# Second-half schedule of the vector engine in the last trips: order of gate, down-projection add, normalisation and low-part split, and the share of the pre-FFN normalisation between the scalar and vector engines

A Trainium2 kernel in raw Bass, reviewed for correctness before it was run.

## The reference

~~~python
import numpy as np
import jax
import jax.numpy as jnp
def _softmax(x, axis=-1):
    return jax.nn.softmax(x, axis=axis)
def _gelu(x):
    return jax.nn.gelu(x, approximate=True)
def _silu(x):
    return jax.nn.silu(x)
def _sigmoid(x):
    return jax.nn.sigmoid(x)
def _layernorm(x, axis=-1, eps=1e-05):
    m = jnp.mean(x, axis=axis, keepdims=True)
    v = jnp.var(x, axis=axis, keepdims=True)
    return (x - m) / jnp.sqrt(v + eps)
def _scatter_add(tgt, idx, src, axis=0):
    return tgt.at[idx].add(src)
def _segment_sum(src, seg, n):
    return jax.ops.segment_sum(src, seg, n)
kernel_name = 'mk_decoder_preln_d1_seqx_r8_b1c0e4'
def setup_inputs(seed: int=0):
    np.random.seed(seed)
    _w = jnp.asarray
    def _rec_inputs():
        import jax
        import jax.numpy as jnp
        _rk = jax.random.key(seed)
        x = 7.22e-05 + 1 * jax.random.normal(jax.random.fold_in(_rk, 1), (16, 128, 256), jnp.float32)
        _lenS = 128 - jax.random.randint(jax.random.fold_in(_rk, 7), (16,), 0, max(1, 128 // 4) + 1, jnp.int32)
        _lenS2 = 128 - jax.random.randint(jax.random.fold_in(_rk, 8), (16,), 0, max(1, 128 // 4) + 1, jnp.int32)
        _ctx_2048P = jax.random.normal(jax.random.fold_in(_rk, 11), (16, 16, 256), jnp.float32)
        _ctx_2048c = jax.random.dirichlet(jax.random.fold_in(_rk, 511), 0.3 * jnp.ones((16,), jnp.float32), (16, 128))
        _ctx_2048t = jnp.einsum('bsk,bkd->bsd', _ctx_2048c, _ctx_2048P)
        _ctx_2048t = _ctx_2048t * jax.lax.rsqrt(jnp.mean(jnp.square(_ctx_2048t)) + 1e-12) * 0.953939
        ctx_2048 = 4.13588e-05 + 0.999923 * (_ctx_2048t + 0.3 * jax.random.normal(jax.random.fold_in(_rk, 611), (16, 128, 256), jnp.float32))
        return (x, ctx_2048)
    x, ctx_2048 = _rec_inputs()
    def _L0_attn_setup():
        import jax, jax.numpy as jnp
        import numpy as np
        D_MODEL = 256
        N_HEADS = 16
        D_HEAD = D_MODEL // N_HEADS
        WINDOW = 64
        SCALE = D_HEAD ** (-0.5)
        key = jax.random.key(seed)
        ks = jax.random.split(key, 5)
        B, S = (2, 512)
        x = jax.random.normal(ks[0], (B, S, D_MODEL), dtype=jnp.float32)
        W_qkv = jax.random.normal(ks[1], (D_MODEL, 3 * D_MODEL), dtype=jnp.float32) * D_MODEL ** (-0.5)
        b_qkv = jax.random.normal(ks[2], (3 * D_MODEL,), dtype=jnp.float32) * 0.02
        W_out = jax.random.normal(ks[3], (D_MODEL, D_MODEL), dtype=jnp.float32) * D_MODEL ** (-0.5)
        b_out = jax.random.normal(ks[4], (D_MODEL,), dtype=jnp.float32) * 0.02
        return {'x': x, 'W_qkv': W_qkv, 'b_qkv': b_qkv, 'W_out': W_out, 'b_out': b_out}
    _L0_attn_all = _L0_attn_setup()
    _L0_attn_in = {k: v for k, v in _L0_attn_all.items() if k in ('W_qkv', 'b_qkv', 'W_out', 'b_out')}
    del _L0_attn_all
    def _L0_xattn_setup():
        import jax, jax.numpy as jnp
        import numpy as np
        B, S, DIM, HD = (4, 128, 256, 128)
        H = DIM // HD
        GN_EPS = 0.001
        def _decay_masks(n_heads, seq_len):
            gam = 1.0 - 2.0 ** (-5.0 - jnp.arange(n_heads, dtype=jnp.float32))
            idx = jnp.arange(seq_len, dtype=jnp.float32)
            expo = idx[None, :] - idx[:, None]
            D = jnp.where(expo[None, :, :] <= 0, gam[:, None, None] ** expo[None, :, :], 0.0)
            return D / jnp.sqrt(D.sum(axis=-1))[:, None, :]
        key = jax.random.key(seed)
        ks = jax.random.split(key, 8)
        x = jax.random.normal(ks[0], (B, S, DIM), dtype=jnp.float32)
        k = jax.random.normal(ks[1], (B, S, DIM), dtype=jnp.float32)
        v = jax.random.normal(ks[2], (B, S, DIM), dtype=jnp.float32)
        Wh = jax.random.normal(ks[3], (H, HD, HD), dtype=jnp.float32) / np.sqrt(HD)
        wg_w = jax.random.normal(ks[4], (DIM, DIM), dtype=jnp.float32) / np.sqrt(DIM)
        wo_w = jax.random.normal(ks[5], (DIM, DIM), dtype=jnp.float32) / np.sqrt(DIM)
        gn_gamma = jnp.ones((DIM,), dtype=jnp.float32)
        gn_beta = jnp.zeros((DIM,), dtype=jnp.float32)
        return {'x': x, 'k': k, 'v': v, 'Wh': Wh, 'wg_w': wg_w, 'wo_w': wo_w, 'gn_gamma': gn_gamma, 'gn_beta': gn_beta}
    _L0_xattn_all = _L0_xattn_setup()
    _L0_xattn_in = {k: v for k, v in _L0_xattn_all.items() if k in ('Wh', 'wg_w', 'wo_w', 'gn_gamma', 'gn_beta')}
    del _L0_xattn_all
    def _L0_ffn_setup():
        import jax, jax.numpy as jnp
        import numpy as np
        DIM = 256
        N_EXPERTS = 8
        TOP_K = 2
        key = jax.random.key(seed)
        ks = jax.random.split(key, 5)
        x = jax.random.normal(ks[0], (4, 512, DIM), dtype=jnp.float32)
        W_up = jax.random.normal(ks[1], (DIM, DIM), dtype=jnp.float32) * (1.0 / np.sqrt(DIM))
        W_down = jax.random.normal(ks[2], (DIM, DIM), dtype=jnp.float32) * (1.0 / np.sqrt(DIM))
        W_gate = jax.random.normal(ks[3], (N_EXPERTS, DIM), dtype=jnp.float32) * (1.0 / np.sqrt(DIM))
        W_expert = jax.random.normal(ks[4], (DIM, DIM), dtype=jnp.float32) * (1.0 / np.sqrt(DIM))
        return {'x': x, 'W_up': W_up, 'W_down': W_down, 'W_gate': W_gate, 'W_expert': W_expert}
    _L0_ffn_all = _L0_ffn_setup()
    _L0_ffn_in = {k: v for k, v in _L0_ffn_all.items() if k in ('W_up', 'W_down', 'W_gate', 'W_expert')}
    del _L0_ffn_all
    return {'x': x, 'ctx_2048': ctx_2048, 'L0_attn_W_qkv': _L0_attn_in['W_qkv'], 'L0_attn_b_qkv': _L0_attn_in['b_qkv'], 'L0_attn_W_out': _L0_attn_in['W_out'], 'L0_attn_b_out': _L0_attn_in['b_out'], 'L0_xattn_Wh': _L0_xattn_in['Wh'], 'L0_xattn_wg_w': _L0_xattn_in['wg_w'], 'L0_xattn_wo_w': _L0_xattn_in['wo_w'], 'L0_xattn_gn_gamma': _L0_xattn_in['gn_gamma'], 'L0_xattn_gn_beta': _L0_xattn_in['gn_beta'], 'L0_ffn_W_up': _L0_ffn_in['W_up'], 'L0_ffn_W_down': _L0_ffn_in['W_down'], 'L0_ffn_W_gate': _L0_ffn_in['W_gate'], 'L0_ffn_W_expert': _L0_ffn_in['W_expert']}
def reference(x, ctx_2048, L0_attn_W_qkv, L0_attn_b_qkv, L0_attn_W_out, L0_attn_b_out, L0_xattn_Wh, L0_xattn_wg_w, L0_xattn_wo_w, L0_xattn_gn_gamma, L0_xattn_gn_beta, L0_ffn_W_up, L0_ffn_W_down, L0_ffn_W_gate, L0_ffn_W_expert):
    import jax
    import jax.numpy as jnp
    def _L0_attn_ref(x, W_qkv, b_qkv, W_out, b_out):
        import jax, jax.numpy as jnp
        import numpy as np
        D_MODEL = 256
        N_HEADS = 16
        D_HEAD = D_MODEL // N_HEADS
        WINDOW = 64
        SCALE = D_HEAD ** (-0.5)
        B, S, D = x.shape
        nb = S // WINDOW
        qkv = x @ W_qkv + b_qkv
        q, k, v = jnp.split(qkv, 3, axis=-1)
        def to_blocks(t):
            return t.reshape(B, nb, WINDOW, N_HEADS, D_HEAD).transpose(0, 3, 1, 2, 4)
        q, k, v = (to_blocks(q), to_blocks(k), to_blocks(v))
        scores = jnp.einsum('bhnqd,bhnkd->bhnqk', q, k) * SCALE
        causal = jnp.tril(jnp.ones((WINDOW, WINDOW), dtype=bool))
        scores = jnp.where(causal, scores, -jnp.inf)
        attn = jax.nn.softmax(scores, axis=-1)
        out = jnp.einsum('bhnqk,bhnkd->bhnqd', attn, v)
        out = out.transpose(0, 2, 3, 1, 4).reshape(B, S, D)
        return out @ W_out + b_out
    def _L0_xattn_ref(x, k, v, Wh, wg_w, wo_w, gn_gamma, gn_beta):
        import jax, jax.numpy as jnp
        import numpy as np
        B, S, DIM, HD = (4, 128, 256, 128)
        H = DIM // HD
        GN_EPS = 0.001
        def _decay_masks(n_heads, seq_len):
            gam = 1.0 - 2.0 ** (-5.0 - jnp.arange(n_heads, dtype=jnp.float32))
            idx = jnp.arange(seq_len, dtype=jnp.float32)
            expo = idx[None, :] - idx[:, None]
            D = jnp.where(expo[None, :, :] <= 0, gam[:, None, None] ** expo[None, :, :], 0.0)
            return D / jnp.sqrt(D.sum(axis=-1))[:, None, :]
        b, s, dim = x.shape
        h, hd, _ = Wh.shape
        xh = x.reshape(b, s, h, hd)
        kh = k.reshape(b, s, h, hd)
        vh = v.reshape(b, s, h, hd)
        Q = jnp.einsum('bshd,hde->bshe', xh, Wh)
        K = jnp.einsum('bshd,hde->bshe', kh, Wh)
        V = jnp.einsum('bshd,hde->bshe', vh, Wh)
        scores = jnp.einsum('bshe,bthe->bhst', Q, K) / jnp.sqrt(jnp.float32(hd))
        Dn = _decay_masks(h, s)
        masked = scores * Dn[None, :, :, :]
        A = jnp.maximum(jnp.abs(masked.sum(axis=0)), 1.0)
        O = jnp.einsum('hst,bthe->bshe', A, V).reshape(b, s, dim)
        mu = O.mean(axis=-1, keepdims=True)
        var = O.var(axis=-1, keepdims=True)
        Y = (O - mu) / jnp.sqrt(var + GN_EPS) * gn_gamma + gn_beta
        W = jax.nn.relu(x @ wg_w)
        return W * Y @ wo_w
    def _L0_ffn_ref(x, W_up, W_down, W_gate, W_expert):
        import jax, jax.numpy as jnp
        import numpy as np
        DIM = 256
        N_EXPERTS = 8
        TOP_K = 2
        logits = jnp.einsum('bsd,ed->bse', x, W_gate)
        routing_weights, selected_experts = jax.lax.top_k(logits, TOP_K)
        shared_out = jnp.einsum('bsd,od->bso', jax.nn.relu(jnp.einsum('bsd,od->bso', x, W_up)), W_down)
        rw = jax.nn.softmax(routing_weights, axis=-1)
        expert_out = jnp.einsum('bsd,do->bso', x, W_expert)
        moe_out = jnp.sum(rw, axis=-1, keepdims=True) * expert_out
        return shared_out + moe_out
    x = x + _L0_attn_ref(_layernorm(x, axis=-1), L0_attn_W_qkv, L0_attn_b_qkv, L0_attn_W_out, L0_attn_b_out)
    x = x + _L0_xattn_ref(_layernorm(x, axis=-1), ctx_2048, ctx_2048, L0_xattn_Wh, L0_xattn_wg_w, L0_xattn_wo_w, L0_xattn_gn_gamma, L0_xattn_gn_beta)
    x = x + _L0_ffn_ref(_layernorm(x, axis=-1), L0_ffn_W_up, L0_ffn_W_down, L0_ffn_W_gate, L0_ffn_W_expert)
    return x
_drawn_inputs = setup_inputs
def setup_inputs(seed=0):
    import zlib
    import numpy as np
    out = dict(_drawn_inputs(seed))
    spreads = {'L0_xattn_gn_gamma': (1.0, 0.2), 'L0_xattn_gn_beta': (0.0, 0.1)}
    factors = {'L0_attn_b_out': 3.044, 'L0_ffn_W_gate': 8.0}
    for name, (base, spread) in spreads.items():
        noise = np.random.default_rng([zlib.crc32(name.encode()), seed]).standard_normal(out[name].shape)
        drawn = base * np.exp(spread * noise) if base else spread * noise
        out[name] = jnp.asarray(drawn.astype(out[name].dtype))
    for name, factor in factors.items():
        out[name] = (out[name] * factor).astype(out[name].dtype)
    return out
~~~

## The kernel before

This version passed the check below.

Parts that the change does not touch are left out, as marked.

~~~python
from contextlib import ExitStack
import concourse.bass as bass
from concourse import mybir
ALU = mybir.AluOpType
ACT = mybir.ActivationFunctionType
F32 = mybir.dt.float32
F32R = mybir.dt.float32r
BF16 = mybir.dt.bfloat16
AX_X = mybir.AxisListType.X
P = 128
LN_EPS = 1e-5
GN_EPS = 1e-3
WINDOW = 64
HEADS = 16
DH = 16
ATT_SCALE = float(DH) ** -0.5
def kernel_body(nc, x, ctx_in, first_in, w_qkv, const_in, weights_in, mask_in, out):
    B, S, D = x.shape
    KT = D // P
    TPC = 2
    NC = B // TPC
    TOK = TPC * P
    NW = S // WINDOW
    HPH = HEADS // KT
    PAIRS = HEADS // 2
    VW = DH + 1
    W2 = KT * D
    E = weights_in.shape[1] // KT - 6 * D
    W_EX = KT * (D + E)
    STEPS = NC - 2
    PART = (3 * W2 + W_EX) // STEPS
    assert S == P and D == 2 * P and NW == 2 and PART * STEPS == 3 * W2 + W_EX
    with ExitStack() as ctx:
        def sb(name, shape, dt=F32):
            return ctx.enter_context(nc.sbuf_tensor(name, shape, dt))
        def pb(name):
            return ctx.enter_context(nc.psum_tensor(name, [P, 512], F32))
        def sem(name):
            return ctx.enter_context(nc.semaphore(name))
# ... lines 40 to 77 left out
        def norm_set(m):
            return tuple(sb(f"{n}{m}", [P, TPC, w] if w else [P, TPC]) for n, w in
                         (("bn", 6), ("mv", 2), ("ve", 0), ("rs", 0), ("neg_mean", 0), ("shift", 0)))
        norm_o = norm_set("_o0"), norm_set("_o1")
# ... lines 82 to 151 left out
        def down_bank(c):
            return o_bank if type(c) is int and c in (NC - 3, NC - 1) else c_bank
        def z_of(c):
            if type(c) is int and c == 1:
                return moe[:, :, :], uT
            return z_full[:, :, :], zT
        def gate(engine, c, k):
            full, _ = z_of(c)
            if type(c) is not int or c > 2:
                engine.wait_ge(zT_lo, c)
            elif c == 2:
                engine.wait_ge(zT_lo, 1)
            if type(c) is int and c == 1:
                full = full.rearrange("p t d -> p (t d)").rearrange("p (k n) -> p k n", k=KT)
            engine.wait_ge(yT_sb, KT * c + k + 1)
            engine.tensor_tensor(full[:, k, :], yT[:, k, :], wT_all[:, k, c, :], ALU.mult).then_inc((z0_sb, z1_sb)[k], 1)
        UNITS = TPC * KT
        NK = HPH
        VX_BANKS = [g_bank[0], t_bank[1], g_bank[0], t_bank[1], g_bank[0], g_bank[0], s_bank[1], g_bank[1]]
        WAKE = 26
        DVE_BLOCKS, ACT_BLOCKS, POOL_BLOCKS = range(0, 5), range(5, 7), range(7, 8)
        EX_BANKS = (s_bank[1], g_bank[0])
# ... lines 174 to 205 left out
        def _(pool):
# ... lines 207 to 255 left out
            add_bias(1)
            def attention(i, first, more):
                if more:
                    norm1(i + 2)
                if first:
# ... lines 261 to 263 left out
                    pool.tensor_tensor(gram[1][:, :, :], gram_sb[:, :, :], gram[0][:, :, :].bitcast(F32),
                                       ALU.subtract).then_inc(gram_lo, 1)
                if more:
                    split_later(i)
                    add_bias(i + 2)
# ... lines 269 to 274 left out
            def scale_and_shift(c, tensors, ag, nm, pe, ps, sh, eps):
                _, mv, ve, rs, neg_mean, shift = tensors
                pool.wait_ge(ag, TPC * (c + 1))
                if type(c) is not int or c > 0:
                    pool.wait_ge(sh, c)
                pool.tensor_tensor(neg_mean[:, :], mv[:, :, 0], minus_one[:, :], ALU.mult).then_inc(nm, 1)
# ... lines 281 to 284 left out
            def norm3(c, which=0):
                scale_and_shift(c, norm_o[which], ag3, nm3, pe3, ps3, sh3, gn_eps)
            def z_lo(c):
                full, parts = z_of(c)
                pool.wait_ge(zT_hi, c + 1)
                pool.tensor_tensor(parts[1][:, :, :], full, parts[0][:, :, :].bitcast(F32),
                                   ALU.subtract).then_inc(zT_lo, 1)
            def norm4(c):
                if type(c) is not int or c > 0:
                    pool.wait_ge(x2n0_sb, c)
                    pool.wait_ge(x2n1_sb, c)
# ... lines 296 to 302 left out
            norm3(1, 1)
            z_lo(0)
            norm3(2)
            z_lo(1)
            norm4(0)
            norm4(1)
# ... lines 309 to 314 left out
            norm4(NC - 2)
            gate(pool, NC - 1, 0)
            add_moe(NC - 4)
            norm4(NC - 1)
            add_moe(NC - 3)
            add_moe(NC - 2)
        @block.scalar
        def _(act):
            act.dma_start(first_sb[:, :], first_in).then_inc(ld_first, 16)
            act.dma_start(const_sb[:, :], const_in).then_inc(ld_const, 16)
            def copy_out(c, filled, bank, dst, done):
                act.wait_ge(filled, c + 1)
                act.activation(dst, halves(bank), ACT.Copy).then_inc(done, 1)
            def hT_out(c):
                copy_out(c, hT_ps, g_bank[0], hT[0][:, :, :], hT_hi)
            def k_out(c, bank):
                act.wait_ge(k_ps, c + 1)
                for k in range(KT):
                    last = act.activation(kT[:, k, :], halves(bank)[:, k, :], ACT.Identity,
                                          bias=bqk_sb[:, KT + k:KT + k + 1])
                last.then_inc(k_sb, 1)
            def q_out(c, bank):
                act.wait_ge(q_ps, c + 1)
                for k in range(KT):
                    last = act.activation(qT[:, k, :], halves(bank)[:, k, :], ACT.Identity,
                                          bias=bqk_sb[:, k:k + 1])
                last.then_inc(q_sb, 1)
            def exps(i, u):
                act.wait_ge(sub_sb, UNITS * i + u + 1)
                p = probs[u % 2]
                act.activation(p[:, :, :], p[:, :, :], ACT.Exp, scale=ATT_SCALE).then_inc(exp_sb, 1)
            def probsT_out(i, u):
                act.wait_ge(pT_ps, UNITS * i + u + 1)
                act.activation(probsT[u % 2][:, :], t_bank[u % 2][:, :], ACT.Copy).then_inc(pT_sb, 1)
            def gate_out(c, bank):
                act.wait_ge(w_ps, c + 1)
                act.activation(wT_all[:, :, c, :], halves(bank), ACT.Relu).then_inc(w_sb, 1)
            def attention(i, first, last):
                exps(i, 0)
                if not last:
                    hT_out(i + 1)
                exps(i, 1)
                probsT_out(i, 0)
                exps(i, 2)
                if not last:
                    k_out(i + 1, g_bank[1])
                probsT_out(i, 1)
                exps(i, 3)
                if not last:
                    act.wait_ge(s_ps, UNITS * (i + 1))
                    q_out(i + 1, g_bank[0])
                probsT_out(i, 2)
                if not first:
                    copy_out(i - 1, x1nT_ps, g_bank[1], x1nT[0][:, :, :], x1nT_hi)
                probsT_out(i, 3)
                if first:
                    act.wait_ge(gram_ps, 1)
                    act.activation(gram_sb[:, :, :], halves(g_bank[1], KT * P), ACT.Copy).then_inc(gram_sb_done, 1)
                else:
                    copy_out(i - 1, qp_ps, t_bank[0], qpT[:, :, :], qp_sb)
                copy_out(i, attT_ps, s_bank[1], attT[0][:, :, :], attT_hi)
                if not first:
                    gate_out(i - 1, g_bank[1])
            act.wait_ge(ld_first, 16)
            act.wait_ge(ld_wqkv, 16)
            for m in (1, 0, 2):
                act.activation(wqkv[0][:, :, m * D:(m + 1) * D], wqkv_raw[:, :, m * D:(m + 1) * D],
                               ACT.Copy).then_inc(wqkv_hi, 1)
                if m == 1:
                    hT_out(0)
            k_out(0, g_bank[1])
            act.wait_ge(k_sb, 1)
            for h in ACT_BLOCKS:
                act.activation(k_heads[:, :, h, :], kT[:, :, :], ACT.Copy,
                               scale=head_rows[:, h:h + 1]).then_inc(first_keys, 1)
            q_out(0, g_bank[0])
            attention(0, True, False)
            with act.Fori(1, NC - 1) as i:
                attention(i, False, False)
            attention(NC - 1, False, True)
            def values_out(c):
                copy_out(c, vx_ps, VX_BANKS[c], v_all[:, c, :, :], vx_sb)
            values_out(0)
            values_out(1)
            copy_out(NC - 1, x1nT_ps, t_bank[0], x1nT[0][:, :, :], x1nT_hi)
            values_out(2)
            values_out(3)
            copy_out(NC - 1, qp_ps, s_bank[1], qpT[:, :, :], qp_sb)
            values_out(4)
            gate_out(NC - 1, s_bank[0])
            def y_out(c, bank=t_bank[0]):
                act.wait_ge(yT_ps, c + 1)
                if type(c) is not int or c > 0:
                    act.wait_ge(z0_sb, c)
                    act.wait_ge(z1_sb, c)
                for k in range(KT):
                    act.activation(yT[:, k, :], halves(bank)[:, k, :], ACT.Identity,
                                   scale=gb_sb[:, k:k + 1], bias=gb_sb[:, KT + k:KT + k + 1]).then_inc(yT_sb, 1)
            def x2n_out(c):
                rs, shift = norm_x2[3], norm_x2[5]
                act.wait_ge(sh4, c + 1)
                if type(c) is not int or c > 0:
                    act.wait_ge(x2nT_ps, c)
                else:
                    act.wait_ge(yT_ps, 2)
                for t in range(1 if type(c) is int and c in (0, 1, NC - 1) else TPC):
                    act.activation(x2n[:, t, :], x_all[:, c, t * D:(t + 1) * D], ACT.Identity,
                                   scale=rs[:, t:t + 1], bias=shift[:, t:t + 1]).then_inc((x2n0_sb, x2n1_sb)[t], 1)
            def on_out(c):
                rs, shift = norm_o[0][3], norm_o[0][5]
                act.wait_ge(sh3, c + 1)
                if type(c) is not int or c > 0:
                    act.wait_ge(yT_ps, c)
                for t in range(TPC):
                    act.activation(on[:, t, :], o_bank[:, t * D:(t + 1) * D], ACT.Identity,
                                   scale=rs[:, t:t + 1], bias=shift[:, t:t + 1]).then_inc(on_sb, 1)
            def z_hi(c):
                full, parts = z_of(c)
                if type(c) is not int or c > 1:
                    act.wait_ge(z_ps, c)
                act.wait_ge(z0_sb, c + 1)
                act.wait_ge(z1_sb, c + 1)
                act.activation(parts[0][:, :, :], full, ACT.Copy).then_inc(zT_hi, 1)
            def x2nT_out(c):
                copy_out(c, x2nT_ps, t_bank[1], x2nT[0][:, :, :], x2nT_hi)
            def u_out(c):
                act.wait_ge(up_ps, c + 1)
                act.activation(uT[0][:, :, :], halves(s_bank[0]), ACT.Relu).then_inc(uT_hi, 1)
            def exp_out(c):
                act.wait_ge(ld_sb, c + 1)
                act.activation(esec[:, :], ldiff[:, :], ACT.Exp).then_inc(es_sb, 1)
            def moe_out(c):
                act.wait_ge(rw_sb, c + 1)
                if type(c) is not int or c > 0:
                    act.wait_ge(out_sb, c)
                for t, bank in enumerate(EX_BANKS):
                    act.activation(moe[:, t, :], bank[:, 0:D], ACT.Copy, scale=rw[:, t:t + 1]).then_inc(moe_sb, 1)
            on_out(0)
            y_out(0)
            z_hi(0)
            y_out(1, s_bank[0])
            z_hi(1)
            on_out(2)
            y_out(2)
            x2n_out(0)
            z_hi(2)
            x2nT_out(0)
            x2n_out(1)
            u_out(0)
            exp_out(0)
            with act.Fori(2, NC - 1) as j:
                x2nT_out(j - 1)
                on_out(j + 1)
                moe_out(j - 2)
                u_out(j - 1)
                y_out(j + 1)
                x2n_out(j)
                exp_out(j - 1)
                z_hi(j + 1)
            x2nT_out(NC - 2)
            moe_out(NC - 3)
            u_out(NC - 2)
            x2n_out(NC - 1)
            exp_out(NC - 2)
            x2nT_out(NC - 1)
            moe_out(NC - 2)
            u_out(NC - 1)
            exp_out(NC - 1)
        @block.vector
        def _(dve):
            def norm_stats(c, src, bn, mv, ag, source=None):
                dve.wait_ge(ld_x0, 16)
                if source is not None:
                    dve.wait_ge(source, c + 1)
                for t in range(TPC):
                    dve.bn_stats(bn[:, t, :], src(t))
                dve.drain()
                for t in range(TPC):
                    dve.bn_aggr(mv[:, t, :], bn[:, t, :]).then_inc(ag, 1)
            def normalize(c, src, dst, mv, rs, ps, done):
                dve.wait_ge(ps, c + 1)
                for t in range(TPC):
                    dve.tensor_scalar(dst[:, t, :], src(t), mv[:, t, 0:1], rs[:, t:t + 1],
                                      ALU.subtract, ALU.mult).then_inc(done, 1)
            def x_tile(c):
                return lambda t: x_all[:, c, t * D:(t + 1) * D]
            def lo_out(c, hi_done, bank, parts, done):
                dve.wait_ge(hi_done, c + 1)
                dve.tensor_tensor(parts[1][:, :, :], halves(bank), parts[0][:, :, :].bitcast(F32),
                                  ALU.subtract).then_inc(done, 1)
            def soften(i, u, started):
                bank = s_bank[u % 2][:, :].rearrange("p (h k) -> p h k", h=HPH)
                dve.wait_ge(s_ps, UNITS * i + u + 1)
                dve.tensor_reduce(rowmax[:, u % 2, :], bank, AX_X, ALU.max).then_inc(max_sb, 1)
                dve.wait_ge(max_sb, UNITS * i + u + 1)
                if started or u >= 2:
                    dve.wait_ge(pT_ps, UNITS * i + u - 1)
                dve.tensor_tensor(probs[u % 2][:, :, :], bank,
                                  rowmax[:, u % 2, :].unsqueeze(2).broadcast_to([P, HPH, WINDOW]),
                                  ALU.subtract).then_inc(sub_sb, 1)
            def v_out(c, bank):
                dve.wait_ge(v_ps, c + 1)
                if type(c) is not int or c > 0:
                    dve.wait_ge(pv_ps, UNITS * c)
                src = bank[:, :].rearrange("p (t j h d) -> p t j h d", t=TPC, h=2, d=DH)
                bias = bv_sb.rearrange("p (j h d) -> p j h d", h=2, d=DH)
                for w in range(NW):
                    for h in range(2):
                        wr = slice(WINDOW * w, WINDOW * w + WINDOW)
                        hr = slice(WINDOW * h, WINDOW * h + WINDOW)
                        last = dve.tensor_tensor(
# ... lines 526 to 542 left out
            def norm2_stats(c):
                norm_stats(c, x_tile(c), bn2, mv2, ag2, x1_sb)
            def attention(i, first, more, last):
                soften(i, 0, not first)
                soften(i, 1, not first)
                if not last:
                    lo_out(i + 1, hT_hi, g_bank[0], hT, hT_lo)
                if first:
                    dve.wait_ge(ld_const, 16)
                    dve.wait_ge(pool_const, 3)
                    v_out(0, g_bank[1])
                else:
                    norm2_stats(i - 1)
                soften(i, 2, not first)
# ... lines 557 to 562 left out
                if first:
                    dve.wait_ge(ld_x, 16)
                if more:
                    norm1_stats(i + 2)
                att_out(i, 1)
                if not last:
                    v_out(i + 1, g_bank[0])
                lo_out(i, attT_hi, s_bank[1], attT, attT_lo)
                if more:
                    norm1(i + 2)
                dve.wait_ge(y_ps, i + 1)
                dve.wait_ge(xb_sb, TPC * (i + 1))
                dve.tensor_tensor(x_all[:, i, :], (s_bank[0] if last else g_bank[1])[:, :], x_all[:, i, :],
                                  ALU.add).then_inc(x1_sb, 1)
            norm1_stats(0)
            norm1(0)
            dve.wait_ge(ld_wqkv, 16)
            for n, m in enumerate((1, 0, 2)):
                dve.wait_ge(wqkv_hi, n + 1)
                at = slice(m * D, (m + 1) * D)
                dve.tensor_tensor(wqkv[1][:, :, at], wqkv_raw[:, :, at], wqkv[0][:, :, at].bitcast(F32),
                                  ALU.subtract).then_inc(wqkv_lo, 1)
                if m == 1:
                    lo_out(0, hT_hi, g_bank[0], hT, hT_lo)
            dve.wait_ge(ld_x1, 16)
            norm1_stats(1)
            dve.wait_ge(ld_first, 16)
            dve.wait_ge(k_sb, 1)
            for h in DVE_BLOCKS:
                dve.tensor_scalar(k_heads[:, :, h, :], kT[:, :, :], head_rows[:, h:h + 1], None,
                                  ALU.mult).then_inc(first_keys, 1)
            norm1(1)
            attention(0, True, True, False)
            with dve.Fori(1, NC - 2) as i:
                attention(i, False, True, False)
            attention(NC - 2, False, False, False)
            attention(NC - 1, False, False, True)
            norm2_stats(NC - 1)
            norm2(NC - 1)
            lo_out(NC - 1, x1nT_hi, t_bank[0], x1nT, x1nT_lo)
            dve.wait_ge(sc_ps, NC)
            dve.tensor_tensor(dec[:, :], c_bank[:, 0:KT * P], decay, ALU.mult).then_inc(dec_sb, 1)
            dve.wait_ge(dec_sb, 1)
            dve.scalar_tensor_tensor(out=dabs[:, :], in0=dec[:, :], scalar=-1.0, in1=dec[:, :],
                                     op0=ALU.mult, op1=ALU.max).then_inc(abs_sb, 1)
            dve.wait_ge(abs_sb, 1)
            dve.tensor_scalar(aT[:, :, :].rearrange("p k n -> p (k n)"), dabs[:, :], 1.0, None,
                              ALU.max).then_inc(aT_sb, 1)
            def o_stats(c, bank, which=0):
                bn, mv = norm_o[which][0:2]
                norm_stats(c, lambda t: bank[:, t * D:(t + 1) * D], bn, mv, ag3, o_ps)
            def x2_out(c, bank):
                dve.wait_ge(z_ps, c + 1)
                dve.tensor_tensor(x_all[:, c, :], bank[:, :], x_all[:, c, :], ALU.add).then_inc(x2_sb, 1)
                norm_stats(c, x_tile(c), norm_x2[0], norm_x2[1], ag4, x2_sb)
            def x2n_out(c):
                dve.wait_ge(ps4, c + 1)
                if type(c) is not int or c > 0:
                    dve.wait_ge(x2nT_ps, c)
                else:
                    dve.wait_ge(yT_ps, 2)
                dve.tensor_scalar(x2n[:, 1, :], x_all[:, c, D:2 * D], norm_x2[1][:, 1, 0:1], norm_x2[3][:, 1:2],
                                  ALU.subtract, ALU.mult).then_inc(x2n1_sb, 1)
            def z_lo(c):
                dve.wait_ge(zT_hi, c + 1)
                dve.tensor_tensor(zT[1][:, :, :], z_full[:, :, :], zT[0][:, :, :].bitcast(F32),
                                  ALU.subtract).then_inc(zT_lo, 1)
            def u_lo(c):
                dve.wait_ge(uT_hi, c + 1)
                dve.scalar_tensor_tensor(out=uT[1][:, :, :], in0=halves(s_bank[0]), scalar=0.0,
                                         in1=uT[0][:, :, :].bitcast(F32), op0=ALU.max,
                                         op1=ALU.subtract).then_inc(uT_lo, 1)
            def route(c):
                dve.wait_ge(ld_x0, 16)
                dve.wait_ge(ex_ps, c + 1)
                for t, bank in enumerate(EX_BANKS):
                    dve.max(top[:, t, :], bank[:, D:D + E]).then_inc(top_sb, 1)
                dve.wait_ge(top_sb, TPC * (c + 1))
                dve.tensor_tensor(ldiff[:, :], top[:, :, 1], top[:, :, 0], ALU.subtract).then_inc(ld_sb, 1)
            def weigh(c):
                dve.wait_ge(es_sb, c + 1)
                dve.tensor_scalar(eden[:, :], esec[:, :], 1.0, None, ALU.add).then_inc(ed_sb, 1)
                dve.wait_ge(ed_sb, c + 1)
                dve.reciprocal(einv[:, :], eden[:, :]).then_inc(ei_sb, 1)
                dve.wait_ge(ei_sb, c + 1)
                for t in range(TPC):
                    last = dve.scalar_tensor_tensor(out=rw[:, t:t + 1], in0=esec[:, t:t + 1], scalar=einv[:, t:t + 1],
                                                    in1=einv[:, t:t + 1], op0=ALU.mult, op1=ALU.add)
                last.then_inc(rw_sb, 1)
            def add_down(c):
                dve.wait_ge(dn_ps, c + 1)
                dve.tensor_tensor(x_all[:, c, :], down_bank(c)[:, :], x_all[:, c, :], ALU.add).then_inc(dn_sb, 1)
            def add_experts(c):
                dve.wait_ge(dn_sb, c + 1)
                dve.wait_ge(rw_sb, c + 1)
                dve.wait_ge(out_sb, c)
                for t, bank in enumerate(EX_BANKS):
                    xt = x_all[:, c, t * D:(t + 1) * D]
                    dve.scalar_tensor_tensor(out=xt, in0=bank[:, 0:D], scalar=rw[:, t:t + 1], in1=xt,
                                             op0=ALU.mult, op1=ALU.add).then_inc(out_sb, 1)
            def second(j, head, tail, more, gated):
                if head:
                    lo_out(j - 1, x2nT_hi, t_bank[1], x2nT, x2nT_lo)
                if not tail:
                    add_down(j - 2)
                if tail:
                    x2_out(j, g_bank[1])
                u_lo(j - 1)
                if gated:
                    gate(dve, j + 1, 1)
                if tail:
                    add_down(j - 2)
                route(j - 1)
                if tail and not gated:
                    x2n_out(j)
                if more:
                    o_stats(j + 2, o_bank)
                if gated:
                    z_lo(j + 1)
                weigh(j - 1)
            def values_out(c):
                dve.wait_ge(vx_ps, c + 1)
                dve.tensor_copy(v_all[:, c, :, :], halves(VX_BANKS[c])).then_inc(vx_sb, 1)
            o_stats(0, o_bank)
            o_stats(1, t_bank[1], 1)
            values_out(5)
            values_out(6)
            dve.wait_ge(ps3, 2)
            for t in range(TPC):
                dve.tensor_scalar(x2n[:, t, :], t_bank[1][:, t * D:(t + 1) * D], norm_o[1][1][:, t, 0:1],
                                  norm_o[1][3][:, t:t + 1], ALU.subtract, ALU.mult).then_inc(on1_sb, 1)
            values_out(7)
            gate(dve, 0, 0)
            gate(dve, 0, 1)
            o_stats(2, o_bank)
            gate(dve, 1, 0)
            gate(dve, 1, 1)
            x2_out(0, g_bank[1])
            x2n_out(0)
            dve.wait_ge(sh4, 1)
            x2_out(1, s_bank[1])
            gate(dve, 2, 0)
            gate(dve, 2, 1)
            o_stats(3, o_bank)
            lo_out(0, x2nT_hi, t_bank[1], x2nT, x2nT_lo)
            z_lo(2)
            u_lo(0)
            x2n_out(1)
            route(0)
            weigh(0)
            with dve.Fori(2, NC - 2) as j:
                second(j, True, True, True, True)
            second(NC - 2, True, True, False, True)
            second(NC - 1, True, True, False, False)
            second(NC, True, False, False, False)
            add_down(NC - 1)
            add_experts(NC - 1)
        @block.tensor
        def _(pe):
            def turn(bank, src, done):
                for k in range(KT):
                    for t in range(TPC):
                        last = pe.transpose(bank[:, k * TOK + t * P:k * TOK + t * P + P],
                                            src[:, t, k * P:(k + 1) * P], ident)
                last.then_inc(done, 1)
            def features(bank, w, col, srcT, done, lo=None, of=range(KT)):
                for wn, sn in ((0, 0), (1, 0), (0, 1)):
                    if sn == 1 and lo is not None:
                        pe.wait_ge(*lo)
                    for f in of:
                        for k in range(KT):
                            last = pe.matmul(bank[:, f * TOK:(f + 1) * TOK],
                                             w[wn][:, k, col + f * P:col + (f + 1) * P], srcT[sn][:, k, :],
                                             start=(f == wn == sn == k == 0), stop=(sn == 1 and k == KT - 1),
                                             skip_group_check=True)
                if f == KT - 1:
                    last.then_inc(done, 1)
            def tokens(banks, srcT, w, width, col, done, lo=None):
                for sn, wn in ((0, 0), (0, 1), (1, 0)):
                    if sn == 1 and lo is not None:
                        pe.wait_ge(*lo)
                    for t, (bank, at) in enumerate(banks):
                        for k in range(KT):
                            last = pe.matmul(bank[:, at:at + width], srcT[sn][:, k, t * P:(t + 1) * P],
                                             w[wn][:, k, col:col + width], start=(at == sn == wn == k == 0),
                                             stop=(sn == 1 and k == KT - 1), skip_group_check=True)
                last.then_inc(done, 1)
            def both(bank):
                return (bank, 0), (bank, D)
            def scores(i, u, started):
                t, k = divmod(u, KT)
                bank = s_bank[u % 2]
                if started or u >= 2:
                    pe.wait_ge(sub_sb, UNITS * i + u - 1)
                pe.matmul(bank[:, :], mask_sel, mask.unsqueeze(1).broadcast_to([P, HPH, WINDOW]),
                          start=True, stop=False, skip_group_check=True)
                if u == 0:
                    if started:
                        pe.wait_ge(kh_dma, 16 * NK * i)
                    else:
                        pe.wait_ge(first_keys, HPH)
                    pe.wait_ge(q_sb, i + 1)
                for w in range(NW):
                    at = t * P + w * WINDOW
                    last = pe.matmul(bank[WINDOW * w:WINDOW * (w + 1), :], qT[:, k, at:at + WINDOW],
                                     k_heads[:, k, :, at:at + WINDOW], start=False, stop=True,
                                     skip_group_check=True)
                last.then_inc(s_ps, 1)
            def turn_probs(i, u, started):
                pe.wait_ge(exp_sb, UNITS * i + u + 1)
                if started or u >= 2:
                    pe.wait_ge(pT_sb, UNITS * i + u - 1)
                for j in range(HPH // 2):
                    src = probs[u % 2][:, 2 * j:2 * j + 2, :].rearrange("p h k -> p (h k)")
                    last = pe.transpose(t_bank[u % 2][:, j * P:(j + 1) * P], src, ident)
                last.then_inc(pT_ps, 1)
            def values(i, u, started):
                t, k = divmod(u, KT)
                pe.wait_ge(pT_sb, UNITS * i + u + 1)
                if u == 0:
                    pe.wait_ge(v_sb, i + 1)
                if k == 0 and (started or t):
                    pe.wait_ge(att_sb, TPC * i + t)
                for j in range(HPH // 2):
                    pair = k * HPH // 2 + j
                    for w in range(NW):
# ... lines 789 to 805 left out
            def cross_scores(c, src, loaded):
                pe.wait_ge(qp_sb, c + 1)
                if loaded is not None:
                    pe.wait_ge(loaded, 16 * (c + 1))
                for t in range(TPC):
# ... lines 811 to 815 left out
            def cross_values(c):
                if VX_BANKS[c] in VX_BANKS[:c]:
                    pe.wait_ge(vx_sb, max(b for b in range(c) if VX_BANKS[b] is VX_BANKS[c]) + 1)
                for h in range(KT):
                    for t in range(TPC):
# ... lines 821 to 823 left out
            def attention(i, first, last):
# ... lines 825 to 827 left out
                if not last:
                    pe.wait_ge(hn_sb, TPC * (i + 2))
                    if first:
                        pe.wait_ge(q_sb, 1)
                    else:
                        pe.wait_ge(v_sb, i + 1)
                    turn(g_bank[0], hn, hT_ps)
# ... lines 835 to 837 left out
                if not last:
                    pe.wait_ge(hT_hi, i + 2)
                    if first:
                        pe.wait_ge(v_sb, 1)
                    else:
                        pe.wait_ge(x1_sb, i)
                    features(g_bank[1], wqkv, D, hT, k_ps, (hT_lo, i + 2))
# ... lines 845 to 850 left out
                if not first:
                    if last:
                        pe.wait_ge(x1_sb, i)
                    else:
                        pe.wait_ge(k_sb, i + 2)
                    cross_turn(i - 1)
# ... lines 857 to 862 left out
                if not first:
# ... lines 864 to 866 left out
                    if not last:
                        cross_gate(i - 1, g_bank[1], range(0, 1))
                else:
                    pe.wait_ge(ld_const, 16)
                    pe.wait_ge(k_sb, i + 2)
# ... lines 872 to 878 left out
                if first:
                    pe.wait_ge(wag_lo, 1)
                    pe.wait_ge(gram_sb_done, 1)
                else:
                    if not last:
                        cross_gate(i - 1, g_bank[1], range(1, KT))
# ... lines 885 to 887 left out
                pe.wait_ge(attT_hi, i + 1)
                tokens(both(s_bank[0] if last else g_bank[1]), attT, wout, D, 0, y_ps, (attT_lo, i + 1))
                if last:
                    cross_gate(i - 1, g_bank[1])
# ... lines 892 to 933 left out
            def cross_out(c, bank=o_bank):
                if type(c) is not int or c > 1:
                    pe.wait_ge(on_sb, TPC * (c - 1))
                for h in range(KT):
# ... lines 938 to 940 left out
            def norm_turn(c):
                if type(c) is int and c == 0:
                    pe.wait_ge(on_sb, TPC)
                else:
                    pe.wait_ge(on_sb, TPC * c)
                    pe.wait_ge(yT_sb, KT * c)
                turn(t_bank[0], on, yT_ps)
            def second(j, head, tail, turns, more):
                if head:
                    pe.wait_ge(x2n0_sb, j)
                    pe.wait_ge(x2n1_sb, j)
                    if type(j) is not int or j > 1:
                        pe.wait_ge(x2nT_lo, j - 1)
                    turn(t_bank[1], x2n, x2nT_ps)
                if not tail and turns is None:
                    stay_awake(8)
                if tail:
                    pe.wait_ge(zT_hi, j + 1)
                    if type(j) is not int or j > 0:
                        pe.wait_ge(x2_sb, j)
                    tokens(both(g_bank[1]), zT, wo, D, 0, z_ps, (zT_lo, j + 1))
                if head:
                    pe.wait_ge(x2nT_hi, j)
                    if type(j) is not int or j > 1:
                        pe.wait_ge(uT_lo, j - 1)
                    features(s_bank[0], wup, 0, x2nT, up_ps, (x2nT_lo, j))
                if turns:
                    norm_turn(j + 1)
                if head:
                    if type(j) is not int or j > 1:
                        pe.wait_ge(moe_sb, TPC * (j - 1))
                    else:
                        pe.wait_ge(x2_sb, 2)
                    tokens([(bank, 0) for bank in EX_BANKS], x2nT, wex, D + E, 0, ex_ps)
                if more:
                    cross_out(j + 2)
                if head:
                    pe.wait_ge(uT_hi, j)
                    if type(j) is not int or 1 < j < NC - 2:
                        pe.wait_ge(dn_sb, j - 1)
                    elif j > NC - 2:
# ... lines 982 to 1013 left out
def kernel(**inputs):
# ... lines 1015 to 1061 left out
    args = [nc.dram_tensor(n, v.shape, _mybir.dt.from_np(v.dtype), kind="ExternalInput").ap()
            for n, v in arrays.items()]
    args.append(nc.dram_tensor("out_0_dram", a["x"].shape, _mybir.dt.from_np(a["x"].dtype),
# ... lines 1065 to 1069 left out
~~~

## The change

The pre-FFN normalisation of chunk NC - 2 is to be split between two engines, as already done for chunks 0, 1 and NC - 1: the scalar engine writes tile 0 of `x2n` and the vector engine writes tile 1. In `second`, the residual add of the down projection moves ahead of the gate, so the vector engine has work while it waits for `yT`. In the last gated step the low-part split `z_lo` moves behind `weigh`.

~~~diff
--- before.py
+++ after.py
@@ -416,9 +416,9 @@
                 if type(c) is not int or c > 0:
                     act.wait_ge(x2nT_ps, c)
                 else:
                     act.wait_ge(yT_ps, 2)
-                for t in range(1 if type(c) is int and c in (0, 1, NC - 1) else TPC):
+                for t in range(1 if type(c) is int and c in (0, 1, NC - 2, NC - 1) else TPC):
                     act.activation(x2n[:, t, :], x_all[:, c, t * D:(t + 1) * D], ACT.Identity,
                                    scale=rs[:, t:t + 1], bias=shift[:, t:t + 1]).then_inc((x2n0_sb, x2n1_sb)[t], 1)
             def on_out(c):
                 rs, shift = norm_o[0][3], norm_o[0][5]
@@ -667,20 +667,24 @@
                     add_down(j - 2)
                 if tail:
                     x2_out(j, g_bank[1])
                 u_lo(j - 1)
+                if tail:
+                    add_down(j - 2)
                 if gated:
                     gate(dve, j + 1, 1)
-                if tail:
-                    add_down(j - 2)
+                if tail and gated and not more:
+                    x2n_out(j)
                 route(j - 1)
                 if tail and not gated:
                     x2n_out(j)
                 if more:
                     o_stats(j + 2, o_bank)
-                if gated:
+                if more:
                     z_lo(j + 1)
                 weigh(j - 1)
+                if gated and not more:
+                    z_lo(j + 1)
             def values_out(c):
                 dve.wait_ge(vx_ps, c + 1)
                 dve.tensor_copy(v_all[:, c, :, :], halves(VX_BANKS[c])).then_inc(vx_sb, 1)
             o_stats(0, o_bank)
~~~

## The check

The check is the build for the chip, then a run in the instruction-level simulator with its race detector on. The run must end, and the outputs must be finite and agree with the reference within bounds. The ways it can end:

A. it passes
B. a data race: two accesses to the same memory (SBUF, PSUM or DRAM) that nothing orders, a PSUM bank conflict among them
C. a semaphore race: a wait that different increments can meet, or an increment or clear that is not ordered with a wait and can change what the wait sees
D. deadlock or hang: instructions wait on each other for ever, whether the build finds the cycle, the simulator stops, or the run times out
E. NaN or inf turns up in an output or on the way
F. wrong values: finite, but they differ from the reference by more than the check allows
G. a read of memory that was never written or still holds another tile's data, or an access out of bounds
H. the build refuses the kernel: no space, an operand or instruction that the hardware rules do not allow, or a check of the builder such as low-precision accumulation
I. the chip stops the program with an error

## The review, before the run

The sizes are B = 16, TPC = 2 and NC = 8. The vector loop runs `second(j, ...)` for j = 2..5, followed by straight-line calls for 6, 7 and 8.

**Who writes `x2n[:, 1, :]` for chunk 6 (least trusted place).** On the vector engine, `if tail and gated and not more: x2n_out(j)` is true only for `second(NC - 2, True, True, False, True)`. It therefore adds one write of tile 1 and one increment of `x2n1_sb` for c = 6.

The scalar engine is meant to drop that tile through `c in (0, 1, NC - 2, NC - 1)`, but the condition begins with `type(c) is int`. The scalar calls are `x2n_out(0)`, `x2n_out(1)`, `x2n_out(j)` inside `with act.Fori(2, NC - 1) as j`, and `x2n_out(NC - 1)`. Chunk 6 is the last trip of that runtime loop, where `j` is not a Python int. The range is then `TPC`, so the scalar engine still writes both tiles. No call ever passes the literal NC - 2, so the new entry in the tuple has no effect.

**What orders the two writes.** The scalar engine waits `sh4 >= 7` and `x2nT_ps >= 6`. The vector engine waits `ps4 >= 7` and `x2nT_ps >= 6`. These waits order each write after the transposes of chunk 5, but not against the other write.

The vector engine's `gate(dve, 7, 1)` waits `yT_sb >= 16`, which the scalar engine's `y_out(7)` supplies just before its `x2n_out(6)`. After that point the vector engine runs one gate multiply and the scalar engine runs tile 0. Both then reach tile 1 at about the same time. This is an unordered write-write pair on the same SBUF bytes.

**`x2n1_sb` counts.** After chunk 5 the count is 6: two from the vector engine and four from the scalar engine. Chunk 6 now adds two and chunk 7 one, giving 9 where 8 are intended.
- The tensor engine's `pe.wait_ge(x2n1_sb, j)` at j = 7 can be met by either increment, so its transpose may read the tile while the other engine writes it.
- At j = 8 the wait on this semaphore can be met before chunk 7's tile 1 exists.
- This is a semaphore race with the same root. The overlapping write completes no later than its own increment, so the data race should be reported first.

**Numerics.** Both engines compute the same normalised value in slightly different forms. Wrong values would not be the first symptom.

**`add_down(j - 2)` before the gate.** It waits `dn_ps >= j - 1`, produced by the tensor engine's `second(j - 1)`. The preceding `x2_out(j)` already waited for `z_ps` from `second(j)`, which is later in that engine's order. The move cannot block, and the bank and the `x_all` slice are unchanged.

**`z_lo` behind `weigh` at j = 6.** `weigh(5)` needs `es_sb >= 6` from `exp_out(5)`, which precedes `z_hi(7)` on the scalar engine. `z_lo(7)` still runs once and brings `zT_lo` to 8. For j = 2..5, `more` and `gated` are both true, so the split stays in place. No cycle found.

**Vector waits in `x2n_out(6)`.** `ps4 >= 7` comes from the Pool engine's `norm4(NC - 2)`, which precedes `gate(pool, NC - 1, 0)`. `x2nT_ps >= 6` is the head of the tensor engine's `second(6)`. Both are reachable, so there is no deadlock.

**`norm_x2` reuse.** `x2_out(7)` overwrites `mv` only after `z_ps >= 8`. The tensor engine reaches that after `x2n0_sb >= 7`, hence after `sh4 >= 7`. Safe.

**Operands.** The vector instruction is the one already used for chunks 0, 1 and 7. It adds no new shape, dtype or uninitialised read.

Chances: A 3, B 62, C 28, D 2, E 0, F 3, G 1, H 1, I 0.

Forecast: B.

## The result

The version failed with a data race.

~~~text
RaceCondition: Single-core race (core 0)
WRITE(x2n) without proper synchronization with prior op WRITE(x2n) which is DVE instruction #410, but this WRITE is only synchronized with DVE instructions through #406.
Prior Instruction I-1230 : DVE TensorScalarPtr wait:S[x2nT_ps]>=6 out=[dt.float32@x2n_set+256:[[512, 128], [1, 256]]] in=[dt.float32@x_all_set+3328:[[4096, 128], [1, 256]], dt.float32@mv_x2_set+2:[[4, 128], [1, 1]], dt.float32@rs_x2_set+1:[[2, 128], [1, 1]]] op0=AluOpType.subtract reverse0=False op1=AluOpType.mult reverse1=False apply_transpose=False is_tensor_scalar_addr=False is_scalar_tensor_tensor=False is_tensor_tensor_scan=False negate_second_output=False  update:S[x2n1_sb]++1
Current Instruction I-656 : ACT Activation out=[dt.float32@x2n_set+256:[[512, 128], [1, 256]]] in=[dt.float32@x_all_set:R[Activation_tmp_654][[4096, 128], [1, 256]], dt.float32@shift_x2_set+1:[[2, 128], [1, 1]], dt.float32@rs_x2_set+1:[[2, 128], [1, 1]], 0] func=ActivationFunctionType.Identity  update:S[x2n1_sb]++1
~~~

## The repair

A later version passed the same check. Against the failing version:

~~~diff
--- before.py
+++ after.py
@@ -456,27 +456,30 @@
             z_hi(1)
             on_out(2)
             y_out(2)
             x2n_out(0)
             z_hi(2)
             x2nT_out(0)
             x2n_out(1)
             u_out(0)
             exp_out(0)
-            with act.Fori(2, NC - 1) as j:
+            def second(j):
                 x2nT_out(j - 1)
                 on_out(j + 1)
                 moe_out(j - 2)
                 u_out(j - 1)
                 y_out(j + 1)
                 x2n_out(j)
                 exp_out(j - 1)
                 z_hi(j + 1)
+            with act.Fori(2, NC - 2) as j:
+                second(j)
+            second(NC - 2)
             x2nT_out(NC - 2)
             moe_out(NC - 3)
             u_out(NC - 2)
             x2n_out(NC - 1)
             exp_out(NC - 2)
             x2nT_out(NC - 1)
             moe_out(NC - 2)
             u_out(NC - 1)
             exp_out(NC - 1)
~~~

## Which parts matter

Each of these was run through the same check:

- only the part of the repair at lines 465 to 465 (from `with act.Fori(2, NC - 1) as j:`) of the failing version: deadlocked ("DeadlockException: Deadlock detected! / simulate(): machine quiescent with 7 timeline(s) still parked — deadlock: /   core 0 I-1073: parked on SemWait { wait: SyncWait { sync_type: semaphore, id: 198, ant_name: Some("x2nT_hi"), wait_mode: sem_ge_reg, wait_value: None, wait_reg: Some("DVE_DVE___fori_1067_i_snap_1070") }, receive_overhead_ns: 7 }")

## Why

**The fault.** Two engines normalise tile 1 of chunk 6 (NC - 2) into the same half of `x2n`. The vector engine gained a write through `if tail and gated and not more:` followed by `x2n_out(j)`. Those flags hold only in `second(NC - 2, True, True, False, True)`.

The scalar engine was to give that tile up through `c in (0, 1, NC - 2, NC - 1)`, but the test starts with `type(c) is int`. The scalar engine reaches chunk 6 as the last trip of `with act.Fori(2, NC - 1) as j:`, where `j` is a loop register. The test is false and the range is `TPC`, so the loop body still writes both tiles. No call passed the literal 6, so the new tuple entry did nothing.

**The message.** The prior write is the vector engine's. Its source `x_all_set+3328` is 6 × 512 + 256, which is chunk 6, tile 1, and its target is `x2n_set+256`. The current write is a scalar activation to the same `x2n_set+256`, with `x_all` addressed through a register, as in a loop body.

Its trip follows from the waits. The vector write waits for `x2nT_ps` at 6, and the sixth transposition waits for `x2n1_sb` at 6, so chunk 5's tile is already written. The unordered scalar write is therefore trip j = 6.

The scalar engine's latest tie to the vector engine is `act.wait_ge(sh4, c + 1)` at 7. The Pool engine raises `sh4` after the second `bn_aggr` of `x2_out(6)`. After that `bn_aggr` come `u_lo(5)`, `add_down(4)`, `gate(dve, 7, 1)` and `x2n_out(6)`. If waits carry no number, these are #407 to #410 and the `bn_aggr` is #406. That fits "only synchronized with DVE instructions through #406".

**The count.** `x2n1_sb` gets two increments for chunks 0 and 1, four for chunks 2 to 5, two for chunk 6 and one for chunk 7. That makes 9 where 8 are meant. This is a second effect of the same fault; the tool stopped at the overlapping write.

**The repair.** The body becomes `def second(j):`, the loop ends one trip earlier with `with act.Fori(2, NC - 2) as j:`, and `second(NC - 2)` follows. Chunk 6 now arrives as a Python int, the tuple entry matches, and the scalar engine writes only tile 0. One writer per tile remains and `x2n1_sb` ends at 8. This is a cure: the second write is gone, not merely ordered or hidden.

The literal changes nothing else in that trip. The other tests in the body are of the form `c > 0`, `c > 1` or `c == 1`, and for these arguments they choose the same waits and buffers as the register did.

**The partial run.** With only the line at 465 replaced, `second` is defined and never called, so trips 2 to 6 vanish from the scalar stream. In code order the scalar engine passes `exp_out(0)` and stops at `x2nT_out(NC - 2)`, which needs `x2nT_ps` at 7. The vector engine enters its loop and stops at its first statement, `lo_out(j - 1, x2nT_hi, ...)`. At j = 2 that needs `x2nT_hi` at 2, and only `x2nT_out(0)` has raised it.

`x2nT_ps` cannot reach 7, since the third transposition needs `x2n0_sb` at 3 and only two increments come before the point where the scalar engine stops. The printed wait on `x2nT_hi` in a vector loop agrees. This run shows that the new definition needs its calls; it tells nothing further about the race.

**Not involved.** The earlier `add_down(j - 2)` and the later `z_lo(j + 1)` stay in the version that passed. Deleting the vector engine's added `x2n_out(j)` should also leave one writer (not run).

**Not settled.** No run shows what the extra increment alone would have done, or whether the outputs would have differed.

## On a chip

It could do harm on a chip: the two tile-1 writes carry nearly equal values, but the surplus `x2n1_sb` increment can let the tensor engine's wait for 8 pass before chunk 7's tile 1 is written, so it would transpose chunk 6's tile again. This rests on the printed code and on the Trainium skill's page "Trainium Architecture — The Big Picture", which says the engines run in parallel and synchronise only through semaphores. It was not run, and part of the tensor engine's code is left out.

## The review in hindsight

The review was right, and one step decided it: "Chunk 6 is the last trip of that runtime loop, where `j` is not a Python int." It set the guard's `type(c) is int` against every scalar-engine call of `x2n_out` and so found that the new tuple entry was dead. Its count of 9 against 8 also holds.

One omission is small. The printed `pool.wait_ge(x2n1_sb, c)` in `norm4` is another consumer of the miscounted semaphore, and at c = 7 either chunk 6 increment meets it. The review named only the tensor engine's waits. Its "Safe." under `norm_x2` reuse still stands, although it followed only `mv`. If `norm4` uses `scale_and_shift` as `norm3` does, `norm4(7)` also waits for `ag4` at 16, which comes from `x2_out(7)`. That follows the vector engine's `x2n_out(6)` in order and needs `z_ps` at 8. That in turn needs `zT_hi` at 8, from `z_hi(7)`, which follows the scalar engine's `x2n_out(6)`. Both chunk 6 writers have then read the normalisation tensors.

Its reason why the data race would be reported before the semaphore race is short, but each chunk 6 increment of `x2n1_sb` is attached to one of the two overlapping writes. The forecast held.

## What to carry to other kernels

When work moves from one engine to another for a particular chunk, list every call that reaches that chunk on both engines and note whether the index is a Python int or a loop register. A guard such as `type(c) is int and c in (...)` is silently false inside a runtime loop whose index is a loop register, so that trip must be taken out of the loop for the guard to act. Then sum the increments of the tile's semaphore over all chunks: a total one too high points to two writers. When a loop body is turned into a function, check that every trip is still called, because missing trips deadlocked here.
